# A change to a kernel

A Trainium2 kernel in raw Bass. Each change is traced through the code before it is run; then its result is given, and at the end why.

## The inputs

From the reference program:

~~~python
kernel_name = 'mk_gnn_resnorm_d1_gnn_r8_fbd0d4'
_drawn_inputs = setup_inputs
def setup_inputs(seed: int=0):
    np.random.seed(seed)
    _w = jnp.asarray
    def _rec_inputs():
        import jax
        import jax.numpy as jnp
        _gk = jax.random.key(seed)
        x = -0.0002117 + 1 * jax.random.normal(jax.random.fold_in(_gk, 1), (1250, 1024), jnp.float32)
        src = jax.random.randint(jax.random.fold_in(_gk, 2), (40000,), 0, 1250, jnp.int32)
        dst = jnp.minimum((1250 * jax.random.uniform(jax.random.fold_in(_gk, 3), (40000,)) ** 2.0).astype(jnp.int32), 9999)
        _o = jnp.argsort(dst, stable=True)
        src = src[_o]
        dst = dst[_o]
        return (x, src, dst)
    x, src, dst = _rec_inputs()
    def _L0_gnn_setup():
        import jax, jax.numpy as jnp
        import numpy as np
        N_NODES = 3125
        N_EDGES = 50000
        D = 1024
        def _sage_layer(h, edge_src, edge_dst, deg_inv, W_self, W_neigh, b):
            msg = h[edge_src]
            agg = jax.ops.segment_sum(msg, edge_dst, num_segments=h.shape[0])
            mean = agg * deg_inv[:, None]
            return h @ W_self + mean @ W_neigh + b
        key = jax.random.key(seed)
        ks = jax.random.split(key, 8)
        s = 1.0 / np.sqrt(D)
        return {'x': jax.random.normal(ks[0], (N_NODES, D), dtype=jnp.float32), 'edge_src': jax.random.randint(ks[1], (N_EDGES,), 0, N_NODES, dtype=jnp.int32), 'edge_dst': jax.random.randint(ks[2], (N_EDGES,), 0, N_NODES, dtype=jnp.int32), 'W_self0': jax.random.normal(ks[3], (D, D), dtype=jnp.float32) * s, 'W_neigh0': jax.random.normal(ks[4], (D, D), dtype=jnp.float32) * s, 'b0': jnp.zeros((D,), dtype=jnp.float32), 'W_self1': jax.random.normal(ks[5], (D, D), dtype=jnp.float32) * s, 'W_neigh1': jax.random.normal(ks[6], (D, D), dtype=jnp.float32) * s, 'b1': jnp.zeros((D,), dtype=jnp.float32)}
    _L0_gnn_all = _L0_gnn_setup()
    _L0_gnn_in = {k: v for k, v in _L0_gnn_all.items() if k in ('W_self0', 'W_neigh0', 'b0', 'W_self1', 'W_neigh1', 'b1')}
    del _L0_gnn_all
    return {'x': x, 'src': src, 'dst': dst, 'L0_gnn_W_self0': _L0_gnn_in['W_self0'], 'L0_gnn_W_neigh0': _L0_gnn_in['W_neigh0'], 'L0_gnn_b0': _L0_gnn_in['b0'], 'L0_gnn_W_self1': _L0_gnn_in['W_self1'], 'L0_gnn_W_neigh1': _L0_gnn_in['W_neigh1'], 'L0_gnn_b1': _L0_gnn_in['b1']}
def setup_inputs(seed=0):
    import zlib
    import numpy as np
    out = dict(_drawn_inputs(seed))
    spreads = {'L0_gnn_b0': (0.0, 0.1), 'L0_gnn_b1': (0.0, 0.1)}
    factors = {}
    for name, (base, spread) in spreads.items():
        noise = np.random.default_rng([zlib.crc32(name.encode()), seed]).standard_normal(out[name].shape)
        drawn = base * np.exp(spread * noise) if base else spread * noise
        out[name] = jnp.asarray(drawn.astype(out[name].dtype))
    for name, factor in factors.items():
        out[name] = (out[name] * factor).astype(out[name].dtype)
    return out
~~~

## The kernel

This version passes the check below. Parts that the changes do not touch are left out, as marked.

~~~python
from contextlib import ExitStack
import concourse.bass as bass
from concourse import mybir
ALU = mybir.AluOpType
ACT = mybir.ActivationFunctionType
AX = mybir.AxisListType
F32 = mybir.dt.float32
F16 = mybir.dt.float16
I32 = mybir.dt.int32
U16 = mybir.dt.uint16
RMAX = bass.bass_isa.ReduceOp.max
P = 128
WIN = 24
# ... lines 14 to 19 stand in the diff
    E = src.shape[0]
    TP = 125
    JT = N // TP
    KT = D // P
    HD = D // 2
    GE = CK * TP
    NG = E // GE
    NWIN = -(-N // WIN)
    NPAD = NWIN * WIN
    HN = JT * WIN
    assert N == TP * JT and D == P * KT and E == GE * NG and HD <= 512 and HN <= 512
    CH = [420, 420, N - 840]
    CO = [0, 420, 840]
    DEG = (6, 7, 2)
    SELF = (4, 5, 3)
    BLK = JT * P
# ... lines 36 to 46 stand in the diff
        def sem(name):
            return ctx.enter_context(nc.semaphore(name))
        xz = sb("xz", [P, 2 * JT * D], F16)
        zh = sb("zh", [P, KT + 1, 2, BLK], F16)
        wn = sb("wn", [P, KT + 1, 2, D], F16)
# ... lines 52 to 61 stand in the diff
        ones = sb("ones", [P, P], F32)
        ones16 = sb("ones16", [P, P], F16)
        dinvT = sb("dinvT", [P, JT], F32)
        b0c = sb("b0c", [P, KT], F32)
        b0h = sb("b0h", [P, KT], F32)
        mx = sb("mx", [P, 5 * KT + 16], F32)
# ... lines 68 to 75 stand in the diff
        ps = ctx.enter_context(nc.psum_tensor("ps", [P, 8, 512], F32))
        xT = [xz[:, i * KT * N:(i + 1) * KT * N].rearrange("p (k n) -> p k n", k=KT) for i in range(2)]
        z1 = [xz[0:TP, i * JT * D:(i + 1) * JT * D].rearrange("p (j d) -> p j d", j=JT) for i in range(2)]
        zflat = zh[:].rearrange("p k h n -> p (k h n)")
        xraw = zflat[:, 0:2 * JT * D].bitcast(F32).rearrange("p (j d) -> p j d", j=JT)
        lo, q, hi, dcol, inside = (table[:, i] for i in range(5))
# ... lines 82 to 89 stand in the diff
        h32 = scratch[:, 2 * 3 * 420:4 * 3 * 420].bitcast(F32).rearrange("p (n c) -> p n c", n=3)
# ... lines 91 to 98 stand in the diff
        xres = [wnf[0:TP, 1 + i, :] for i in range(2)]
        ybuf = [wnf[0:TP, 3 + i, :] for i in range(2)]
        obuf = [wnf[0:TP, 5 + i, :] for i in range(2)]
        def raw(w, k, n=1):
            return w[:, k + 1:k + 1 + n].rearrange("p k h d -> p k (h d)").bitcast(F32)
        def bank(b, n=2):
            return ps[:, b:b + n, :].rearrange("p b c -> p (b c)")
        col = {}
        def c(name, rows=P):
            i = col.setdefault(name, len(col))
            assert i < 64, name
            return S[0:rows, i:i + 1]
        edges_in = sem("edges_in")
        x_in = [sem(f"x_in{j}") for j in range(JT)]
        wn0_in = [sem(f"wn0_in{k}") for k in range(KT // 2)]
        w_in = {n: sem(f"{n}_in") for n in ("ws0", "wn1", "ws1")}
# ... lines 115 to 120 stand in the diff
        edges_turned = sem("edges_turned")
        edges_diag = sem("edges_diag")
        edges_spread = sem("edges_spread")
        table_ready = sem("table_ready")
        onehots_made = sem("onehots_made")
        counts_ready = sem("counts_ready")
# ... lines 127 to 129 left out
        sums_done = sem("sums_done")
        win_step = sem("win_step")
        max_done = sem("max_done")
        maxes_ready = sem("maxes_ready")
        max_spread = sem("max_spread")
        scale_ready = sem("scale_ready")
# ... lines 136 to 168 left out
        SPLIT = ["wn0", "ws0", "wn1", "ws1"]
        MC = {"x": 0} | {n: JT + KT * m for m, n in enumerate(SPLIT)}
# ... lines 171 to 179 left out
        def _(sp):
            sp.dma_start(eraw[:, 0, :], dst.rearrange("(g e) -> g e", e=RE)).then_inc(edges_in, 16)
            sp.dma_start(eraw[:, 1, :], src.rearrange("(g e) -> g e", e=RE)).then_inc(edges_in, 16)
# ... lines 183 to 185 left out
            sp.dma_start(b0c[:], b0.rearrange("(f p) -> p f", p=P), allow_slow_non_contiguous=True).then_inc(b0_in, 16)
# ... lines 187 to 193 left out
            sp.dma_start(b1bc, b1.rearrange("(a d) -> a d", a=1).to_broadcast([TP, D])).then_inc(b1_in, 16)
# ... lines 195 to 204 left out
        def _(pool):
            own = [0]
            def link(ins):
                own[0] += 1
                ins.then_inc(pool_step, 1)
                pool.wait_ge(pool_step, own[0])
            link(pool.memset(ones[:], 1.0))
            link(pool.memset(ones16[:], 1.0))
            link(pool.affine_select(out=ident[:], in_=ones[:], compare_op=ALU.is_equal, fill=0.0, base=0,
                                    pattern=[[-1, P]], channel_multiplier=1))
            link(pool.memset(mx[:], 0.0))
            pool.iota(iota_lo[:], [[1, P]], base=0, channel_multiplier=0,
# ... lines 217 to 222 stand in the diff
                if not first:
                    pool.wait_ge(counts_added, s)
                pool.wait_ge(counts_copied, s + 1)
                apart(pool)
                a = A32[0:TP, :, bass.ds(base, WIN // 2)]
                pool.tensor_tensor(a, a, stage32[0:TP, r], ALU.add).then_inc(counts_added, 1)
            def ring(i):
                _, bases = nc.values_load_multi_w_load_instructions(
                    base_i[0:1, bass.ds(RING * i, RING)], engines=[pool.engine], min_val=0,
                    max_val=(NPAD - WIN) // 2, skip_runtime_bounds_check_because="clamped where it is computed")
                for r in range(RING):
                    add(RING * i + r, r, isinstance(i, int) and i == 0 and r == 0, bases[r])
# ... lines 235 to 244 stand in the diff
            with pool.Fori(EARLY // RING, (EARLY + 4 * GT) // RING) as i:
                ring(i)
            spread(3)
            with pool.Fori((EARLY + 4 * GT) // RING, NG // RING) as i:
                ring(i)
            with pool.If(nwin > 1):
                with pool.Fori(1, nwin) as w:
                    with pool.Fori(0, NG // RING) as i:
                        for r in range(RING):
                            add(w * NG + RING * i + r, r, False, w * (WIN // 2))
# ... lines 255 to 257 left out
            def residual(i):
                for r in range(2):
                    pool.wait_ge(x_again[r], 16 * (i + 1))
                    pool.tensor_tensor(xres[r], xres[r], b1bc, ALU.add).then_inc(xb_ready, 1)
            with pool.Fori(0, IT) as i:
                residual(i)
        @block.tensor
        def _(pe):
            pe.wait_ge(consts_ready, 2)
            for t in range(2):
                pe.wait_ge(edges_float, t + 1)
                for b in range(GR * CK):
                    ins = pe.transpose(ps[0:TP, 6 + t, b * NR:(b + 1) * NR], ef[:, t, b * TP:(b + 1) * TP],
# ... lines 271 to 288 stand in the diff
                    pe.wait_ge(table_ready, 1)
                if j >= 3:
                    pe.wait_ge(panel_out, j - 2)
                for k in range(KT):
                    b, o = divmod(k * P, 512)
                    ins = pe.transpose(ps[:, 2 * (j % 3) + b, o:o + TP], xraw[0:TP, j, k * P:(k + 1) * P],
                                       ident[0:TP, 0:TP])
                ins.then_inc(panel_ready, 1)
            def panel(i, r, lhs, w, layer):
                t = 2 * i + r
                pe.wait_ge(panel_out, (1 + layer) * JT + t - 1)
                if layer == 1 and isinstance(t, int) and t == 1:
# ... lines 301 to 311 stand in the diff
                        for b in bs:
                            for half in range(2):
                                ins = pe.matmul(ps[0:TP, 2 * r + half, :], lhs(a, k, t),
# ... lines 315 to 317 left out
                ins.then_inc(panel_ready, 1)
            def node_tiles(lhs, w, layer):
                for r in range(2):
                    panel(0, r, lhs, w, layer)
                with pe.Fori(1, IT - 1 + layer) as i:
                    for r in range(2):
                        panel(i, r, lhs, w, layer)
                if layer == 0:
                    for r in range(2):
                        panel(IT - 1, r, lhs, w, layer)
            pe.wait_ge(table_ready, 1)
            nwin = pe.value_load(nwin_i[0:1, 0:1], min_val=1, max_val=NWIN)
            pe.wait_ge(panel_out, JT)
# ... lines 331 to 339 stand in the diff
                for k in range(KT):
                    for a, b in ((0, 0), (0, 1), (1, 0)):
                        pe.matmul(ps[:, SELF[n], 0:CH[n]], ws[:, k, a, bass.ds(f * P, P)],
                                  xT[b][:, k, CO[n]:CO[n] + CH[n]],
                                  start=(k == 0 and a == 0 and b == 0), stop=(k == KT - 1 and a == 1))
            def neighbour_part(f, n):
                for j in range(JT):
                    for a in range(2):
                        ins = pe.matmul(ps[:, n, 0:CH[n]], zflat[0:TP, bass.ds((2 * f + 2 + a) * BLK + j * P, P)],
                                        AF[0:TP, j, CO[n]:CO[n] + CH[n]],
                                        start=(j == 0 and a == 0), stop=(j == JT - 1 and a == 1))
                ins.then_inc(unit_ready, 1)
            pe.wait_ge(w_low, 2 * KT)
            pe.wait_ge(counts_copied, nwin * NG)
# ... lines 354 to 358 left out
            for t in range(JT):
                for j in range(JT):
                    ins = pe.matmul(ps[0:TP, 6, t:t + 1], AF[0:TP, j, t * TP:(t + 1) * TP], ones16[0:TP, 0:1],
                                    start=(j == 0), stop=(j == JT - 1))
            ins.then_inc(deg_ready, 1)
            neighbour_part(0, 0)
            pe.wait_ge(dinv_diag, 1)
            for n in range(3):
                for t in range(4 * n, min(4 * n + 4, JT)):
                    ins = pe.matmul(ps[:, DEG[n], (t % 4) * TP:(t % 4 + 1) * TP], ones[0:TP, :], dp[:, t, :],
                                    start=True, stop=True)
                ins.then_inc(dinv_spread, 1)
# ... lines 371 to 381 left out
            def tile(i, r, first):
# ... lines 383 to 397 left out
                for j in range(JT):
                    for b in range(2):
                        for half in range(2):
                            ins = pe.matmul(ps[0:TP, g + 2 + half, :], AF[0:TP, j, bass.ds(t * TP, TP)],
                                            z1[b][:, j, half * HD:(half + 1) * HD],
                                            start=(j == 0 and b == 0), stop=(j == JT - 1 and b == 1))
                ins.then_inc(out_ready, 1)
            tile(0, 0, True)
            tile(0, 1, True)
            with pe.Fori(1, IT) as i:
# ... lines 408 to 410 left out
        def _(act):
            def take(s, r, banks):
                act.wait_ge(counts_ready, s + 1)
                if not (isinstance(s, int) and s < RING):
                    act.wait_ge(counts_added, s - RING + 1)
                act.activation(stage[0:TP, r], ps[0:TP, 8 - banks + r % banks, 0:HN].rearrange("p (j w) -> p j w", j=JT),
                               ACT.Copy).then_inc(counts_copied, 1)
            act.wait_ge(consts_ready, 2)
            for j in range(JT):
                act.wait_ge(x_in[j], 16)
# ... lines 421 to 430 stand in the diff
                act.wait_ge(panel_ready, j + 1)
# ... lines 432 to 439 stand in the diff
                    act.wait_ge(sums_done, JT + n + 1)
            def split(name, k):
                n = SPLIT.index(name)
                if name != "wn0":
                    act.wait_ge(w_low, n * KT + k)
                w, wr, _ = WN[name]
# ... lines 446 to 454 stand in the diff
                act.wait_ge(w_in["ws0"], 16 * KT // 2)
                act.activation(wn[:, KT, 0, :], raw(ws, k).rearrange("p k d -> p (k d)"), ACT.Abs,
                               accum_out=mx[:, MC["ws0"] + k:MC["ws0"] + k + 1]).then_inc(sums_done, 1)
                act.wait_ge(sums_done, JT + KT // 2 + k + 1)
            def panels(i, layer, splits=None, sums=False):
# ... lines 460 to 468 stand in the diff
                    act.wait_ge(panel_ready, (1 + layer) * JT + t + 1)
                    p = bank(2 * r)[0:TP]
                    if layer == 0:
                        act.activation(z0out(0, t), p.rearrange("p (f c) -> p f c", f=KT), ACT.Copy,
                                       scale=2.0 ** -13).then_inc(high_ready, 1)
# ... lines 474 to 485 stand in the diff
                with act.Fori(1, nwin) as w:
                    with act.Fori(0, NG // RING) as i:
                        for r in range(RING):
                            take(w * NG + RING * i + r, r, RING)
# ... lines 490 to 502 left out
            act.wait_ge(scale_ready, 4)
# ... lines 504 to 510 left out
            act.wait_ge(scale_ready, 5)
            with act.Fori(0, 2) as i:
                panels(i, 1)
            act.wait_ge(scale_ready, 6)
# ... lines 515 to 517 left out
            def finish(i, r, first):
# ... lines 519 to 524 left out
                act.activation(obuf[r], ybuf[r], ACT.Identity, bias=ln[0:TP, r, 3:4],
                               scale=ln[0:TP, r, 2:3]).then_inc(o_ready, 1)
# ... lines 527 to 530 left out
            with act.Fori(1, IT) as i:
# ... lines 532 to 536 left out
        def _(dve):
            own = [0]
            def link(ins):
# ... lines 540 to 586 stand in the diff
                step(dve.tensor_scalar(tmp, qv, 0.0, None, ALU.is_ge))
                step(dve.scalar_tensor_tensor(tmp, qv, float(WIN), tmp, ALU.is_lt, ALU.mult))
                step(dve.tensor_tensor(qv, qv, hiv, ALU.add))
                step(dve.tensor_tensor(qv, qv, tmp, ALU.mult))
                step(dve.tensor_scalar(qv, qv, -1.0, None, ALU.add))
# ... lines 592 to 599 stand in the diff
                                      None, ALU.is_equal)
                    ins = dve.tensor_scalar(qhot[0:TP, r, k, :], iota_q[0:TP, :], q[0:TP, b, bass.ds(row, 1)],
                                            None, ALU.is_equal)
                ins.then_inc(onehots_made, 1)
            def pow2(name, source):
                link(dve.tensor_scalar(c("t_" + name), source, 2.0 ** -40, None, ALU.max))
                link(dve.tensor_scalar(c("p_" + name).bitcast(I32), c("t_" + name).bitcast(I32), 0x7F800000, None,
                                       ALU.bitwise_and))
                link(dve.reciprocal(c("r_" + name), c("p_" + name)))
            def scale(name):
                n = ORDER.index(name)
                dve.wait_ge(max_spread, n + 1)
                pow2(name, c("all" + name))
                ins = dve.tensor_scalar(c("s_" + name), c("r_" + name), 8192.0, None, ALU.mult)
                own[0] += 1
                ins.then_inc(dve_step, 1)
                dve.wait_ge(dve_step, own[0])
            def signal(s):
                dve.sem_inc(s, 1)
            def tensor_max(name, n, cols):
                dve.tensor_reduce(c("max" + name), mx[:, cols:cols + n], AX.X, ALU.max).then_inc(maxes_ready, 1)
            def wmax(name, k):
                dve.wait_ge(w_in[name], 16 * KT // 2)
                dve.tensor_reduce(mx[:, bass.ds(MC[name] + k // 2, 1)],
                                  WN[name][1][:, bass.ds(k + 1, 2)].rearrange("p k h d -> p (k h d)").bitcast(F32),
                                  AX.X, ALU.max, apply_absolute_value=True).then_inc(max_done, 1)
            def lsplit(name, k):
                n = SPLIT.index(name)
                dve.wait_ge(w_high, n * KT + k + 1)
                w, wr, _ = WN[name]
                dve.scalar_tensor_tensor(w[:, bass.ds(k, 1), 1, :].rearrange("p k d -> p (k d)"),
                                         wr[:, bass.ds(k + 1, 1)].rearrange("p k h d -> p (k h d)").bitcast(F32),
                                         c("s_" + name),
                                         w[:, bass.ds(k, 1), 0, :].rearrange("p k d -> p (k d)"),
                                         ALU.mult, ALU.subtract).then_inc(w_low, 1)
            def xlow(j):
                dve.wait_ge(high_ready, j + 1)
                dve.scalar_tensor_tensor(xT[1][:, :, j * TP:(j + 1) * TP],
# ... lines 638 to 669 stand in the diff
                if layer == 0:
                    dve.scalar_tensor_tensor(zh[0:TP, 1:KT + 1, 1, bass.ds(t * P, P)],
                                             p.rearrange("p (f c) -> p f c", f=KT), 2.0 ** -13,
                                             zh[0:TP, 1:KT + 1, 0, bass.ds(t * P, P)],
                                             ALU.mult, ALU.subtract).then_inc(panel_out, 1)
                else:
# ... lines 676 to 703 stand in the diff
                    dve.wait_ge(onehots_made, w * NG)
                    n_step = [0]
                    def step(ins):
                        n_step[0] += 1
                        ins.then_inc(win_step, 1)
                        dve.wait_ge(win_step, (w - 1) * 7 + n_step[0])
# ... lines 710 to 718 stand in the diff
            mul("bound", "p_x", "pw", 4.0)
            dve.wait_ge(max_spread, ORDER.index("b0") + 1)
            link(dve.tensor_tensor(c("bound"), c("bound"), c("allb0"), ALU.add))
            pow2("h", c("bound"))
            link(dve.tensor_scalar(c("s_h"), c("r_h"), 2.0 ** 14, None, ALU.mult))
# ... lines 724 to 727 left out
            link(dve.tensor_scalar(b0h[:], b0c[:], c("s_h"), None, ALU.mult))
            low(JT - 1, 1, 0)
            dve.wait_ge(counts_added, nwin * NG)
            dve.tensor_copy(AF[0:TP], A[0:TP]).then_inc(A_ready, 1)
# ... lines 732 to 734 left out
            dve.tensor_tensor(dp, dinvT[0:TP].rearrange("p (j a) -> p j a", a=1).to_broadcast([TP, JT, TP]),
                              ident[0:TP, 0:TP].rearrange("p (a n) -> p a n", a=1).to_broadcast([TP, JT, TP]),
                              ALU.mult).then_inc(dinv_diag, 1)
# ... lines 738 to 743 left out
            def hlow(f, n):
                dve.wait_ge(h_high, 3 * f + n + 1)
                dve.tensor_tensor(zflat[:, bass.ds((2 * f + 1) * BLK + CO[n], CH[n])], h32[:, n, 0:CH[n]],
                                  zflat[:, bass.ds(2 * f * BLK + CO[n], CH[n])], ALU.subtract).then_inc(h_low, 1)
                dve.tensor_reduce(hmx[:, bass.ds(3 * f + n, 1)], h32[:, n, 0:CH[n]], AX.X,
                                  ALU.max).then_inc(hmax_done, 1)
            def unit(f, n):
                v = 3 * f + n
                dve.wait_ge(unit_ready, v + 1)
                dve.tensor_tensor(pre[:, n, 0:CH[n]], ps[:, n, 0:CH[n]], dinvbc[:, CO[n]:CO[n] + CH[n]],
                                  ALU.mult).then_inc(dsum, 1)
                dve.wait_ge(dsum, v + 1)
                dve.scalar_tensor_tensor(pre[:, n, 0:CH[n]], ps[:, SELF[n], 0:CH[n]], c("cs"), pre[:, n, 0:CH[n]],
                                         ALU.mult, ALU.add).then_inc(pre_ready, 1)
# ... lines 758 to 769 left out
            dve.wait_ge(max_done, 2 * (KT // 2))
            tensor_max("wn1", KT // 2, MC["wn1"])
            scale("wn1")
            signal(scale_ready)
            with dve.Fori(3, KT - 1) as f:
                units(f)
                for k in range(2):
                    lsplit("wn1", 2 * f - 6 + k)
# ... lines 778 to 780 left out
            dve.tensor_reduce(c("maxh"), hmx[:], AX.X, ALU.max).then_inc(maxes_ready, 1)
            dve.wait_ge(max_spread, ORDER.index("h") + 1)
            pow2("hs", c("allh"))
            link(dve.tensor_scalar(c("s_z1"), c("r_hs"), 2.0 ** -10, None, ALU.mult))
            signal(scale_ready)
# ... lines 786 to 801 stand in the diff
                g = 4 * (1 - r)
                y = ybuf[r]
                dve.wait_ge(xb_ready, t + 1)
                dve.wait_ge(out_ready, t + 1)
                if not first:
                    dve.wait_ge(o_ready, t - 1)
                dve.scalar_tensor_tensor(y, bank(g + 2)[0:TP], dinvT[0:TP, bass.ds(t, 1)], xres[r],
                                         ALU.mult, ALU.add).then_inc(y_part, 1)
                dve.wait_ge(y_part, t + 1)
                dve.scalar_tensor_tensor(y, bank(g)[0:TP], c("cs1", TP), y, ALU.mult, ALU.add).then_inc(y_ready, 1)
                dve.wait_ge(y_ready, t + 1)
                for h in range(2):
                    ins = dve.bn_stats(st[0:TP, r, 6 * h:6 * h + 6], y[:, h * HD:(h + 1) * HD])
                ins.then_inc(stat_ready, 1)
# ... lines 816 to 819 left out
                dve.tensor_scalar(ln[0:TP, r, 0:1], mv[0:TP, r, 1:2], 1e-5, None, ALU.add).then_inc(var_ready, 1)
# ... lines 821 to 823 left out
                dve.scalar_tensor_tensor(ln[0:TP, r, 3:4], mv[0:TP, r, 0:1], -1.0, ln[0:TP, r, 2:3],
                                         ALU.mult, ALU.mult).then_inc(shift_ready, 1)
# ... lines 826 to 847 left out
~~~

## The check

Each version is built for the chip and then run in the instruction-level simulator with its race detector on. The run must end, and the outputs must be finite and agree with the reference within bounds. A version can fail by a data race, a semaphore race, a deadlock, NaN or inf, wrong values, a read of memory that it has not written, or a refusal by the build. The simulator fills memory that was never written with NaN and refuses most reads of bytes that still belong to an earlier tile. The race detector takes semaphore waits and drains, with what follows from them, as order. Queue order serves between TensorE's matmuls and transposes, except in the row-tile case below; on another engine it does not order a compute instruction's write after an earlier compute instruction's read, whatever the distance. It also counts as data races, when nothing orders them, two engines on one PSUM bank and 32-partition quadrant, reads included; two matmuls from different row tiles of one tiling mode into one bank and quadrant; and two Pool instructions in which different Q7 cores both read or both write the same 16 partitions, the cores being counted from each operand's start partition. A wait on an engine's compute instruction covers its earlier compute instructions. Most reads of SBUF or PSUM bytes last written under another tensor's name are refused, padding included.

## Change 1, to the kernel above

~~~diff
--- before.py
+++ after.py
@@ -14,6 +14,7 @@
 CK = 2
 GR = 2
 RING = 4
+HOT = 8
 ZK = 2 * P
 def gnn_kernel(nc, x, src, dst, Wn0, Ws0, b0, Wn1, Ws1, b1, out):
     N, D = x.shape
@@ -36,11 +37,12 @@
     RE = GR * GE
     NR = NG // GR
     GT = NG // JT
-    EARLY = GT
+    EARLY = HOT
+    LATE = NG - EARLY - (JT - 1) * GT
     GK = GT // KT
     IT = JT // 2
     SAME = 7
-    assert GT == GK * KT and GT % RING == 0 and NR * RE == E and SAME * GE <= 2048 - 2 * (GE - 1) + GE
+    assert GT == GK * KT and GT % HOT == 0 and LATE % HOT == 0 and 0 < LATE <= GT and NR * RE == E and SAME * GE <= 2048 - 2 * (GE - 1) + GE
     with ExitStack() as ctx:
         def sb(name, shape, dt):
             return ctx.enter_context(nc.sbuf_tensor(name, shape, dt))
@@ -52,10 +54,10 @@
         ws = sb("ws", [P, KT + 1, 2, D], F16)
         A = sb("A", [P, JT, NPAD], U16)
         scratch = sb("scratch", [P, 5120], F16)
-        lohot = sb("lohot", [P, RING, CK, P], F16)
+        lohot = sb("lohot", [P, HOT, CK, P], F16)
         table = sb("table", [P, 5, GR * CK, NR], F32)
-        basebc = sb("basebc", [P, GR, NR], F32)
-        base_i = sb("base_i", [1, GR * NR], I32)
+        basebc = sb("basebc", [P, NG], F32)
+        base_i = sb("base_i", [1, NG], I32)
         iota_lo = sb("iota_lo", [P, P], F16)
         iota_q = sb("iota_q", [P, HN], F16)
         ident = sb("ident", [P, P], F32)
@@ -68,8 +70,8 @@
         hmx = sb("hmx", [P, 3 * KT], F32)
         S = sb("S", [P, 64], F32)
         nwin_i = sb("nwin_i", [1, 2], I32)
-        SG = sb("SG", [P, 4, GR], F32)
-        fl = sb("fl", [P, 6], F32)
+        SG = sb("SG", [P, 2, GR], F32)
+        fl = sb("fl", [P, 8], F32)
         st = sb("st", [P, 2, 12], F32)
         mv = sb("mv", [P, 2, 2], F32)
         ln = sb("ln", [P, 2, 4], F32)
@@ -82,8 +84,8 @@
         dinvbc = table[:].rearrange("p a k g -> p (a k g)")[:, 0:N]
         AF = A[:].bitcast(F16)
         A32 = A[:].bitcast(I32)
-        QH = RING * CK * HN
-        qhot = scratch[:, 0:QH].rearrange("p (s c n) -> p s c n", s=RING, c=CK)
+        QH = HOT * CK * HN
+        qhot = scratch[:, 0:QH].rearrange("p (s c n) -> p s c n", s=HOT, c=CK)
         stage = scratch[:, QH:QH + RING * HN].bitcast(U16).rearrange("p (s j w) -> p s j w", s=RING, j=JT)
         stage32 = scratch[:, QH:QH + RING * HN].bitcast(I32).rearrange("p (s j w) -> p s j w", s=RING, j=JT)
         pre = scratch[:, 0:2 * 3 * 420].bitcast(F32).rearrange("p (n c) -> p n c", n=3)
@@ -91,8 +93,9 @@
         dp = scratch[0:TP, 0:2 * N].bitcast(F32).rearrange("p (j n) -> p j n", j=JT)
         eraw = xz[0:NR, 0:4 * RE].bitcast(I32).rearrange("p (t e) -> p t e", t=2)
         ef = xz[0:NR, 4 * RE:8 * RE].bitcast(F32).rearrange("p (t e) -> p t e", t=2)
-        NF = GR * NR + 2 * GR
-        eb = xz[0:NR, 8 * RE:8 * RE + 2 * NF].bitcast(F32)
+        eb = xz[0:NR, 8 * RE:8 * RE + 4 * NG].bitcast(F32).rearrange("p (a g h) -> p a g h", a=2, h=GR)
+        lt = xz[:, 8 * RE + 4 * NG:8 * RE + 10 * NG].bitcast(F32).rearrange("p (a g) -> p a g", a=3)
+        gflag = lt[:, 2]
         unread = xz[:, 16 * D:17 * D]
         wnf = wn[:].rearrange("p k h d -> p k (h d)").bitcast(F32)
         b1bc = wnf[0:TP, 0, :]
@@ -115,6 +118,7 @@
         b0_in = sem("b0_in")
         b1_in = sem("b1_in")
         consts_ready = sem("consts_ready")
+        A_zeroed = sem("A_zeroed")
         dve_step = sem("dve_step")
         pool_step = sem("pool_step")
         edges_float = sem("edges_float")
@@ -217,6 +221,7 @@
                       allow_small_or_imprecise_dtypes=True).then_inc(consts_ready, 1)
             pool.iota(iota_q[:], [[1, HN]], base=0, channel_multiplier=0,
                       allow_small_or_imprecise_dtypes=True).then_inc(consts_ready, 1)
+            pool.memset(A32, 0).then_inc(A_zeroed, 1)
             pool.wait_ge(table_ready, 1)
             nwin = pool.value_load(nwin_i[0:1, 0:1], min_val=1, max_val=NWIN)
             def add(s, r, first, base):
@@ -235,10 +240,9 @@
             def spread(n):
                 pool.wait_ge(maxes_ready, n + 1)
                 pool.partition_all_reduce(c("all" + ORDER[n]), c("max" + ORDER[n]), P, RMAX).then_inc(max_spread, 1)
-            ring(0)
-            ring(1)
             spread(0)
-            with pool.Fori(2, EARLY // RING) as i:
+            pool.wait_ge(A_zeroed, 1)
+            for i in range(EARLY // RING):
                 ring(i)
             spread(1)
             spread(2)
@@ -271,18 +275,19 @@
                                        ident[0:NR, 0:NR])
                 ins.then_inc(edges_turned, 1)
             pe.wait_ge(edges_diag, 1)
-            pe.matmul(ps[:, 5, 0:NF], ones[0:NR, :], eb[:, 0:NF], start=True, stop=True).then_inc(
-                edges_spread, 1)
-            def count(s, r, banks):
+            pe.matmul(ps[:, 5, 0:2 * NG], ones[0:NR, :], eb.rearrange("p a g h -> p (a g h)"), start=True,
+                      stop=True).then_inc(edges_spread, 1)
+            def count(s, r, slot, banks):
                 pe.wait_ge(onehots_made, s + 1)
                 if not (isinstance(s, int) and s < banks):
                     pe.wait_ge(counts_copied, s - banks + 1)
                 for k in range(CK):
-                    ins = pe.matmul(ps[0:TP, 8 - banks + r % banks, 0:HN], lohot[0:TP, r, k, 0:TP], qhot[0:TP, r, k, :],
+                    ins = pe.matmul(ps[0:TP, 8 - banks + r, 0:HN], lohot[0:TP, slot, k, 0:TP],
+                                    qhot[0:TP, slot, k, :],
                                     start=(k == 0), stop=(k == CK - 1))
                 ins.then_inc(counts_ready, 1)
             for s in range(EARLY):
-                count(s, s % RING, 2)
+                count(s, s % 2, s % HOT, 2)
             for j in range(JT):
                 pe.wait_ge(x_in[j], 16)
                 if j == 2:
@@ -301,11 +306,11 @@
                     pe.wait_ge(pre_ready, 3 * KT)
                 for k in range(KT):
                     if layer == 0:
+                        for g in range(k * GK, (k + 1) * GK):
+                            if not (isinstance(t, int) and t == JT - 1 and g >= LATE):
+                                count(EARLY + t * GT + g, g % RING, g % HOT, RING)
                         if isinstance(i, int) and t == 0:
                             pe.wait_ge(w_low, k + 1)
-                        for g in range(GK):
-                            if not (isinstance(t, int) and t == JT - 1):
-                                count(EARLY + t * GT + k * GK + g, (k * GK + g) % RING, RING)
                     elif isinstance(i, int) and t == 0:
                         pe.wait_ge(h_low, 3 * (k + 1))
                     for a, bs in ((0, (0, 1)), (1, (0,))):
@@ -331,9 +336,9 @@
             node_tiles(lambda a, k, t: xT[a][:, k, bass.ds(t * TP, TP)], wn, 0)
             with pe.If(nwin > 1):
                 with pe.Fori(1, nwin) as w:
-                    with pe.Fori(0, NG // RING) as i:
-                        for r in range(RING):
-                            count(w * NG + RING * i + r, r, RING)
+                    with pe.Fori(0, NG // HOT) as i:
+                        for r in range(HOT):
+                            count(w * NG + HOT * i + r, r % RING, r, RING)
             def self_part(f, n):
                 if not isinstance(f, int):
                     pe.wait_ge(pre_ready, 3 * f + n - 2)
@@ -421,10 +426,7 @@
                 act.activation(unread[0:TP], xraw[0:TP, j, :], ACT.Abs,
                                accum_out=mx[0:TP, j:j + 1]).then_inc(sums_done, 1)
                 act.wait_ge(sums_done, j + 1)
-                if j in (5, 6, 7):
-                    for s in range(4 * (j - 5), 4 * (j - 4)):
-                        take(s, s % RING, 2)
-            for s in range(12, EARLY):
+            for s in range(EARLY):
                 take(s, s % RING, 2)
             act.wait_ge(scale_ready, 1)
             for j in range(JT):
@@ -432,8 +434,8 @@
                 act.activation(xT[0][:, :, j * TP:(j + 1) * TP],
                                bank(2 * (j % 3)).rearrange("p (k n) -> p k n", n=P)[:, :, 0:TP],
                                ACT.Copy, scale=c("s_x")).then_inc(high_ready, 1)
-                if j in (2, 4, 6, 9):
-                    n = (2, 4, 6, 9).index(j)
+                if j in (2, 4, 6, 7):
+                    n = (2, 4, 6, 7).index(j)
                     act.wait_ge(wn0_in[n], 16)
                     act.activation(wn[:, KT, 0, :], raw(ws, 2 * n + 1).rearrange("p k d -> p (k d)"), ACT.Abs,
                                    accum_out=mx[:, MC["wn0"] + 2 * n + 1:MC["wn0"] + 2 * n + 2]).then_inc(sums_done, 1)
@@ -446,9 +448,6 @@
                 act.activation(w[:, bass.ds(k, 1), 0, :].rearrange("p k d -> p (k d)"),
                                wr[:, bass.ds(k + 1, 1)].rearrange("p k h d -> p (k h d)").bitcast(F32),
                                ACT.Copy, scale=c("s_" + name)).then_inc(w_high, 1)
-            act.wait_ge(scale_ready, 2)
-            for k in range(KT):
-                split("wn0", k)
             def z0out(a, t):
                 return zh[0:TP, 1:KT + 1, a, bass.ds(t * P, P)]
             def row_sums(k):
@@ -460,9 +459,17 @@
                 for r in range(2):
                     t = 2 * i + r
                     for g in range(GT):
-                        if layer == 0 and not (isinstance(t, int) and t == JT - 1):
+                        if layer == 0 and isinstance(t, int) and t == 0 and g % GK == 0:
+                            for k in range(0 if g == 0 else g // GK + 1, min(g // GK + 2, KT)):
+                                split("wn0", k)
+                        if layer == 0 and not (isinstance(t, int) and t == JT - 1 and g >= LATE):
                             take(EARLY + t * GT + g, g % RING, RING)
-                        if splits and g in (3, 9):
+                        if splits == "ws0":
+                            if g == 7:
+                                split(splits, 2 * i - 4 + r)
+                            if isinstance(t, int) and t == JT - 1 and g in (3, 5):
+                                split(splits, KT - 3 + g // 2)
+                        elif splits and g in (3, 9):
                             split(splits, 4 * i - 8 + 2 * r + g // 6)
                         if sums and g % 4 == 3:
                             row_sums(4 * r + g // 4)
@@ -474,12 +481,13 @@
                     else:
                         act.activation(z1[0][:, bass.ds(t, 1), :].rearrange("p j d -> p (j d)"), p, ACT.Copy,
                                        scale=c("s_z1", TP)).then_inc(high_ready, 1)
+            act.wait_ge(scale_ready, 2)
             panels(0, 0)
             panels(1, 0, sums=True)
             act.wait_ge(scale_ready, 3)
             with act.Fori(2, 4) as i:
                 panels(i, 0, "ws0")
-            panels(4, 0)
+            panels(4, 0, "ws0")
             act.wait_ge(table_ready, 1)
             nwin = act.value_load(nwin_i[0:1, 0:1], min_val=1, max_val=NWIN)
             with act.If(nwin > 1):
@@ -540,47 +548,51 @@
                 own[0] += 1
                 ins.then_inc(dve_step, 1)
                 dve.wait_ge(dve_step, own[0])
-            link(dve.memset(A[:].bitcast(I32), 0))
             dve.wait_ge(edges_in, 32)
             for t in range(2):
                 dve.tensor_copy(ef[:, t, :], eraw[:, t, :]).then_inc(edges_float, 1)
             dve.wait_ge(edges_float, 2)
             rows = ef[:, 0, :].rearrange("p (h e) -> p h e", h=GR)
-            least, base, top, span = (SG[0:NR, i] for i in range(4))
+            least, top = SG[0:NR, 0], SG[0:NR, 1]
             link(dve.tensor_reduce(least, rows, AX.X, ALU.min))
             link(dve.tensor_reduce(top, rows, AX.X, ALU.max))
-            R = 1.5 * 2.0 ** 23
-            link(dve.tensor_scalar(base, least, 0.5, -0.25, ALU.mult, ALU.add))
-            link(dve.tensor_scalar(base, base, R, -R, ALU.add, ALU.add))
-            link(dve.tensor_scalar(base, base, 2.0, float(NPAD - WIN), ALU.mult, ALU.min))
-            link(dve.tensor_tensor(span, top, base, ALU.subtract))
             dve.wait_ge(consts_ready, 2)
-            for h in range(GR):
-                dve.tensor_scalar(eb[:, h * NR:(h + 1) * NR], ident[0:NR, 0:NR], base[:, h:h + 1], None, ALU.mult)
-            dve.tensor_scalar(eb[:, GR * NR:GR * NR + GR], span, float(WIN), None, ALU.is_ge)
-            dve.tensor_tensor(eb[:, GR * NR + GR:NF], top, least, ALU.is_equal).then_inc(edges_diag, 1)
+            for m in range(2):
+                for h in range(GR):
+                    ins = dve.tensor_scalar(eb[:, m, :, h], ident[0:NR, 0:NR], SG[0:NR, m, h:h + 1], None, ALU.mult)
+            ins.then_inc(edges_diag, 1)
             dve.wait_ge(edges_turned, 2)
             lov, hiv, dv = lo[0:TP], hi[0:TP], dcol[0:TP]
             srcp = ps[0:TP, 7, 0:GR * CK * NR].rearrange("p (k g) -> p k g", k=GR * CK)
             dstp = ps[0:TP, 6, 0:GR * CK * NR].rearrange("p (k g) -> p k g", k=GR * CK)
             dve.tensor_copy(dv, dstp)
             link(dve.tensor_scalar(lov, srcp, 1.0 / TP, 0.5 / TP - 0.5, ALU.mult, ALU.add))
+            R = 1.5 * 2.0 ** 23
             link(dve.tensor_scalar(hiv, lov, R, -R, ALU.add, ALU.add))
             dve.scalar_tensor_tensor(lov, hiv, -float(TP), srcp, ALU.mult, ALU.add)
             link(dve.tensor_scalar(hiv, hiv, float(WIN), 1.0, ALU.mult, ALU.add))
             dve.wait_ge(edges_spread, 1)
-            flags = ps[:, 5, GR * NR:NF].rearrange("p (a h) -> p a h", a=2)
-            link(dve.tensor_reduce(fl[:, 0:2], flags, AX.X, ALU.add))
-            dve.tensor_scalar(fl[:, 2:3], fl[:, 0:1], 1.0, None, ALU.is_lt)
-            link(dve.tensor_scalar(fl[:, 3:4], fl[:, 1:2], float(SAME), None, ALU.is_lt))
-            link(dve.tensor_tensor(fl[:, 4:5], fl[:, 2:3], fl[:, 3:4], ALU.mult))
-            dve.tensor_scalar(nwin_i[0:1, 0:1], fl[0:1, 4:5], -float(NWIN - 1), float(NWIN), ALU.mult, ALU.add)
-            link(dve.tensor_scalar(basebc[:].rearrange("p h g -> p (h g)"), ps[:, 5, 0:GR * NR], fl[:, 4:5], None,
-                                   ALU.mult))
-            dve.tensor_scalar(base_i[:].rearrange("p (g h) -> p h g", h=GR), basebc[0:1], 0.5, None,
-                              ALU.mult).then_inc(table_ready, 1)
+            link(dve.tensor_copy(lt[:, 0:2].rearrange("p a g -> p (a g)"), ps[:, 5, 0:2 * NG]))
+            least, top = lt[:, 0], lt[:, 1]
+            base = basebc[:]
+            link(dve.tensor_scalar(base, least, 0.5, -0.25, ALU.mult, ALU.add))
+            dve.tensor_tensor(gflag, top, least, ALU.is_equal)
+            link(dve.tensor_scalar(base, base, R, -R, ALU.add, ALU.add))
+            dve.tensor_reduce(fl[:, 1:2], gflag, AX.X, ALU.add)
+            link(dve.tensor_scalar(base, base, 2.0, float(NPAD - WIN), ALU.mult, ALU.min))
+            link(dve.tensor_tensor(gflag, top, base, ALU.subtract))
+            link(dve.tensor_reduce(fl[:, 0:1], gflag, AX.X, ALU.max))
+            link(dve.tensor_tensor(gflag[:, 1:NG], top[:, 0:NG - 1], least[:, 1:NG], ALU.is_gt))
+            link(dve.tensor_reduce(fl[:, 2:3], gflag[:, 1:NG], AX.X, ALU.max))
+            dve.tensor_scalar(fl[:, 3:4], fl[:, 0:1], float(WIN), None, ALU.is_lt)
+            link(dve.tensor_scalar(fl[:, 4:5], fl[:, 1:2], float(SAME), None, ALU.is_lt))
+            link(dve.tensor_tensor(fl[:, 5:6], fl[:, 3:4], fl[:, 4:5], ALU.mult))
+            link(dve.tensor_tensor(fl[:, 6:7], fl[:, 5:6], fl[:, 2:3], ALU.is_gt))
+            dve.tensor_scalar(nwin_i[0:1, 0:1], fl[0:1, 6:7], -float(NWIN - 1), float(NWIN), ALU.mult, ALU.add)
+            link(dve.tensor_scalar(base, base, fl[:, 6:7], None, ALU.mult))
+            dve.tensor_scalar(base_i[:], basebc[0:1], 0.5, None, ALU.mult).then_inc(table_ready, 1)
             def find_q(step):
-                bb = basebc[0:TP].rearrange("p h (c g) -> p h c g", c=1).to_broadcast([TP, GR, CK, NR])
+                bb = basebc[0:TP].rearrange("p (g h c) -> p h c g", h=GR, c=1).to_broadcast([TP, GR, CK, NR])
                 qv = q[0:TP]
                 step(dve.tensor_tensor(qv.rearrange("p (h c) g -> p h c g", h=GR),
                                        dv.rearrange("p (h c) g -> p h c g", h=GR), bb, ALU.subtract))
@@ -592,8 +604,8 @@
             tmp = inside[0:TP]
             find_q(link)
             def onehots(s, r, row):
-                if not (isinstance(s, int) and s < RING):
-                    dve.wait_ge(counts_ready, s - RING + 1)
+                if not (isinstance(s, int) and s < HOT):
+                    dve.wait_ge(counts_ready, s - HOT + 1)
                 for k in range(CK):
                     b = (r % GR) * CK + k
                     dve.tensor_scalar(lohot[0:TP, r, k, :], iota_lo[0:TP, :], lo[0:TP, b, bass.ds(row, 1)],
@@ -638,32 +650,34 @@
                                          bank(2 * (j % 3)).rearrange("p (k n) -> p k n", n=P)[:, :, 0:TP],
                                          c("s_x"), xT[0][:, :, j * TP:(j + 1) * TP],
                                          ALU.mult, ALU.subtract).then_inc(panel_out, 1)
-            for s in range(12):
-                onehots(s, s % RING, s // GR)
-            dve.wait_ge(sums_done, JT)
-            tensor_max("x", JT, 0)
-            for s in range(12, EARLY):
-                onehots(s, s % RING, s // GR)
-            scale("x")
-            signal(scale_ready)
-            for n in range(KT // 2):
-                xlow(2 * n)
-                xlow(2 * n + 1)
+            def ahead(s0, n):
+                for s in range(s0, s0 + n):
+                    onehots(s, s % HOT, s // GR)
+            def max_wn0(n):
                 dve.wait_ge(wn0_in[n], 16)
                 dve.tensor_reduce(mx[:, MC["wn0"] + 2 * n:MC["wn0"] + 2 * n + 1],
                                   raw(ws, 2 * n).rearrange("p k d -> p (k d)"),
                                   AX.X, ALU.max, apply_absolute_value=True).then_inc(max_done, 1)
-            for j in range(KT, JT):
+            ahead(0, EARLY)
+            dve.wait_ge(sums_done, JT)
+            tensor_max("x", JT, 0)
+            ahead(EARLY, 2)
+            scale("x")
+            signal(scale_ready)
+            for j in range(JT):
                 xlow(j)
-            dve.wait_ge(max_done, KT // 2)
-            dve.wait_ge(sums_done, JT + KT // 2)
-            tensor_max("wn0", KT, MC["wn0"])
-            dve.wait_ge(b0_in, 16)
-            dve.tensor_reduce(c("maxb0"), b0c[:], AX.X, ALU.max, apply_absolute_value=True).then_inc(maxes_ready, 1)
+                for n in {1: (0,), 3: (1,), 5: (2, 3)}.get(j, ()):
+                    max_wn0(n)
+                if j == 6:
+                    dve.wait_ge(max_done, KT // 2)
+                    dve.wait_ge(sums_done, JT + KT // 2)
+                    tensor_max("wn0", KT, MC["wn0"])
+                    dve.wait_ge(b0_in, 16)
+                    dve.tensor_reduce(c("maxb0"), b0c[:], AX.X, ALU.max,
+                                      apply_absolute_value=True).then_inc(maxes_ready, 1)
+            ahead(EARLY + 2, HOT - 2)
             scale("wn0")
             signal(scale_ready)
-            for k in range(KT):
-                lsplit("wn0", k)
             def low(t, r, layer):
                 dve.wait_ge(high_ready, (1 + layer) * JT + t + 1)
                 p = bank(2 * r)[0:TP]
@@ -676,28 +690,43 @@
                     dve.scalar_tensor_tensor(z1[1][:, bass.ds(t, 1), :].rearrange("p j d -> p (j d)"), p,
                                              c("s_z1", TP), z1[0][:, bass.ds(t, 1), :].rearrange("p j d -> p (j d)"),
                                              ALU.mult, ALU.subtract).then_inc(panel_out, 1)
-            def groups(i, extra, layer=0):
-                for r in range(2):
-                    t = 2 * i + r
-                    for g in range(GT):
-                        if layer == 0 and not (isinstance(t, int) and t == JT - 1):
-                            onehots(EARLY + t * GT + g, g % RING, (EARLY + t * GT) // GR + g // GR
-                                    if isinstance(t, int) else EARLY // GR + t * (GT // GR) + g // GR)
-                        if g == (2 if layer == 0 else 0) and not (isinstance(i, int) and t == 0):
-                            low(t - 1, 1 - r, layer)
-                        if g in (6, 12):
-                            extra(i, 2 * r + g // 6 - 1)
             def nothing(i, m):
                 pass
-            groups(0, nothing)
-            groups(1, nothing)
+            def z_tile(i, r, extra=nothing):
+                t = 2 * i + r
+                first = isinstance(t, int) and t == 0
+                for g in range(GT):
+                    if first and g % GK == 0:
+                        lsplit("wn0", g // GK)
+                    if not (first and g % GK or isinstance(t, int) and t == JT - 1 and g >= LATE):
+                        n = HOT + g // GK if first else g
+                        onehots(EARLY + t * GT + n, n % HOT, EARLY // GR + t * (GT // GR) + n // GR)
+                    if g == 6 and not first:
+                        low(t - 1, 1 - r, 0)
+                    if g % 2:
+                        extra(t, g)
+            for t in range(4):
+                z_tile(t // 2, t % 2)
             dve.wait_ge(sums_done, JT + KT // 2 + KT)
             tensor_max("ws0", KT, MC["ws0"])
             scale("ws0")
             signal(scale_ready)
+            def split_ws0(t, g):
+                if g == 11:
+                    lsplit("ws0", t - 4)
+                if isinstance(t, int) and t == JT - 1 and g in (13, 15):
+                    lsplit("ws0", KT - 8 + g // 2)
             with dve.Fori(2, 4) as i:
-                groups(i, lambda i, m: lsplit("ws0", 4 * i - 8 + m))
-            groups(4, nothing)
+                for r in range(2):
+                    z_tile(i, r, split_ws0)
+            for r in range(2):
+                z_tile(JT // 2 - 1, r, split_ws0)
+            def groups(i, extra):
+                for r in range(2):
+                    if not (isinstance(i, int) and i == 0 and r == 0):
+                        low(2 * i + r - 1, 1 - r, 1)
+                    for m in range(2):
+                        extra(i, 2 * r + m)
             nwin = dve.value_load(nwin_i[0:1, 0:1], min_val=1, max_val=NWIN)
             with dve.If(nwin > 1):
                 with dve.Fori(1, nwin) as w:
@@ -710,9 +739,9 @@
                     step(dve.tensor_scalar(basebc[:], basebc[:], float(WIN), None, ALU.add))
                     find_q(step)
                     apart(dve)
-                    with dve.Fori(0, NG // RING) as i:
-                        for r in range(RING):
-                            onehots(w * NG + RING * i + r, r, i * (RING // GR) + r // GR)
+                    with dve.Fori(0, NG // HOT) as i:
+                        for r in range(HOT):
+                            onehots(w * NG + HOT * i + r, r, i * (HOT // GR) + r // GR)
             def mul(o, a, b, f=1.0):
                 link(dve.scalar_tensor_tensor(c(o), c(a), f, c(b), ALU.mult, ALU.mult))
             link(dve.tensor_tensor(c("pw"), c("p_wn0"), c("p_ws0"), ALU.add))
@@ -786,16 +815,16 @@
             mul("ca1", "p_h", "p_wn1", 2.0 ** -17)
             mul("ca1", "ca1", "p_hs")
             link(dve.tensor_scalar(dinvT[0:TP], dinvT[0:TP], c("ca1", TP), None, ALU.mult))
-            groups(0, nothing, 1)
-            groups(1, lambda i, m: wmax("ws1", 2 * m), 1)
+            groups(0, nothing)
+            groups(1, lambda i, m: wmax("ws1", 2 * m))
             dve.wait_ge(max_done, 3 * (KT // 2))
             tensor_max("ws1", KT // 2, MC["ws1"])
             scale("ws1")
             signal(scale_ready)
             mul("cs1", "p_h", "p_ws1", 2.0 ** -27)
             with dve.Fori(2, 4) as i:
-                groups(i, lambda i, m: lsplit("ws1", 4 * i - 8 + m), 1)
-            groups(4, nothing, 1)
+                groups(i, lambda i, m: lsplit("ws1", 4 * i - 8 + m))
+            groups(4, nothing)
             low(JT - 1, 1, 1)
             def finish(i, r, first):
                 t = 2 * i + r
~~~

### Trace

**1. The hunks, in order.**
- HOT=8 is new. EARLY goes from 16 to 8, and LATE = 160-8-9*16 = 8.
- `lohot`/`qhot` get eight slots; `stage` keeps four and moves to start at QH.
- `basebc`, `SG`, `fl`, `eb` are reshaped; `lt`/`gflag` are new in `xz`.
- `A_zeroed` is new: the memset of A moves from DVE to Pool.
- Pool runs `spread(0)` before `ring(0)`, `ring(1)`.
- PE `count` takes separate bank and slot indices, the spread matmul is 320 wide, and counts move before the `w_low` wait.
- ACT takes 0..7 after the x loop. The wn0 splits are interleaved in tile 0, and ws0 is split over tiles 4..9.
- DVE gets a new table calculation, `ahead`, `max_wn0`, `z_tile`, `split_ws0`, and a shorter `groups`.

**2. Shapes and space.** N=1250, JT=10, KT=8, NG=160, NR=80, GT=16, GK=2, HN=240, IT=5. The assert gives 16%8=0, 8%8=0, 0<8<=16. QH = 8*2*240 = 3840, plus stage 960 = 4800 of 5120. SBUF per partition: xz 40960, zh 46080, wn and ws 73728, A 25440, scratch 10240, lohot 4096, table 6400, basebc and base_i 1280, iotas 736, ident/ones/ones16 1280, and about 900 in small tensors. The sum is about 211140, below about 212,800. It fits.

**3. New xz views.** `eb` covers fp16 elements 4000..4640, which is 320 floats = 2*80*2. `lt` covers 4640..5600, which is 480 floats = 3*160. The matmul writes `ps[:, 5, 0:320]`, within one bank. `link(dve.tensor_copy(lt[:, 0:2]...` writes least and top on all partitions after `edges_spread`. `gflag` is written before each reduce, with a `link` between. ACT overwrites this area with xT[0] only after scale_ready 1, which DVE signals after those links. Column (g,h) holds group 2g+h, matching `(g h c)` in `find_q`.

**4. A zeroed on Pool.** Could an add read A before the memset finishes? `pool.wait_ge(A_zeroed, 1)` stands before the first ring, and no other engine's printed line touches A until `AF`. Closed.

**5. Start-up ring.** Pool's `spread(0)` needs maxes_ready 1. DVE gives it after onehots 0..7, which have no counts wait, and sums_done 10, which ACT reaches on `x_in` alone. PE count(2) waits for counts_copied 1 until ACT leaves that loop. DVE's onehots 8 and 9 need counts_ready 1 and 2, which PE gives without a copy. ACT take(4) needs counts_added 1, available after `spread(0)`. No cycle.

**6. x panels.** DVE after j=6 waits for sums_done 14. ACT's fourth wn0 sum is at j=7, which needs PE transpose 7, gated by panel_out 5; DVE has already given 7. Closed.

**7. Banks.** Early counts use banks 6 and 7 on both sides. In tiles, s=8+16t+g gives bank 4+g%4, and `take` reads the same. At s=10, bank 6 was last used by s=6, and the wait is counts_copied 7. Banks 4 and 5 from transpose 8 are freed by `pe.wait_ge(panel_out, JT)`.

**8. Tile 0.** ACT splits 0 and 1 at g=0, 2 at g=2, and 7 at g=12. DVE alternates lsplit(m) with onehots 16+m, the latter waiting for counts_ready 9+m. PE at k counts 8+2k and 9+2k, then waits for w_low k+1. At k=4, s=17 needs onehots(17), made after lsplit(1). At k=7, s=22 and 23 need lsplit(7), thus split 7, after take(19); that was counted at k=5. No cycle.

**9. A middle tile.** At t=1 DVE makes 24..29, then `low(0)` waits for high_ready 11. Panel 0's counts through 23 are already made, so PE finishes it and ACT copies it. Slots are s%8, with counts_ready s-7 guarding reuse. Closed.

**10. ws0 splits on ACT.** The lines are `if g == 7: split(splits, 2 * i - 4 + r)` and, at t=9, `g in (3, 5): split(splits, KT - 3 + g // 2)`. By hand:
- i=2: k=0 (t=4), k=1 (t=5).
- i=3: k=2 (t=6), k=3 (t=7).
- i=4, r=0: k=4 (t=8), at g=7.
- i=4, r=1 (t=9): g=3 gives k=5+1=6, g=5 gives k=7, and g=7 gives k=8-4+1=5.

So on ACT's queue the order in the last tile is 6, 7, 5. Does `split` tolerate it? It begins with `act.wait_ge(w_low, n * KT + k)` with n=1, so split 6 waits for w_low 14.

**11. Who can raise w_low to 14?** wn0 gave 8. DVE's `if g == 11: lsplit("ws0", t - 4)` gives k=0..4 in tiles 4..8, making 13. The fourteenth is lsplit(5) at t=9, g=11, beginning with `dve.wait_ge(w_high, n * KT + k + 1)` = 14. w_high stands at 8 from wn0 plus 5 from ws0 splits 0..4, that is 13. The fourteenth increment comes from whichever split ACT issues next, and that is split 6, held on w_low 14. Split 5 is queued behind it.

**12. Can another increment break it?** `t` is a Python int in `panels(4, 0, "ws0")`, so the branch is taken. Every printed w_low increment is in `lsplit`, and DVE's later ones (6, 7, wn1, ws1) stand behind lsplit(5) in its queue. The w_high increment is in `split` on ACT. The cycle is ACT split 6 -> DVE lsplit 5 -> w_high 14 -> ACT.

**13. Rest of the queues.** ACT stops at g=3 after take(155), while PE, Pool and DVE wait behind it; Pool's later adds need copies ACT no longer makes. DVE's order 5, 6, 7 at g=11, 13, 15 is itself right. The layer-1 `groups` keeps `low` for t-1 and the final `low(JT - 1, 1, 1)`; its split calls keep the old k formula.

**14. Weighing.** Table, ring, banks and space close. The wait cycle in tile 9 depends on no timing and no data, so it is met on every schedule. No earlier race or bad read was found. The forecast is that the run will stop with ACT at w_low 14 and DVE unable to get past w_high 14.

Verdict before the run: it deadlocks (chance of passing: 3 in 100).

### Result

The version deadlocked.

~~~text
DeadlockException: Deadlock detected!
simulate(): machine quiescent with 9 timeline(s) still parked — deadlock:
  Core 0: DVE waits for ACT, ACT waits for DVE.
  The program has branches, so an instruction said to be still to come may never run.
  Core 0: DVE is stuck at I-6135 (TensorScalarPtr, kernel.py:642): w_high (Sem143) is 13 and must be >= 14. ACT I-3955 (Activation, kernel.py:448) would add 1, but ACT is stuck at it; 8 more instructions would add to it.
  Core 0: ACT is stuck at I-3955 (Activation, kernel.py:448): w_low (Sem144) is 13 and must be >= 14. DVE I-6135 (TensorScalarPtr, kernel.py:642) would add 1, but DVE is stuck at it; 8 more instructions would add to it.
  Core 0: SP is stuck at I-80 (DMACopy, kernel.py:180): unit_ready (Sem150) is 0 and must be >= 24. PE I-1804 (Matmult, kernel.py:353) would add 1, but comes 192 instructions after I-1609, where PE is stuck; 5 more instructions would add to it.
  Core 0: PE is stuck at I-1609 (RegisterAlu, just before kernel.py:347): w_low (Sem144) is 13 and must be >= 16. DVE I-6135 (TensorScalarPtr, kernel.py:642) would add 1, but DVE is stuck at it; 8 more instructions would add to it.
  Core 0: PL is stuck at I-316 (EventSemaphore, just before kernel.py:233): counts_copied (Sem131) is 156 and must be >= 157. ACT I-3958 (Activation, kernel.py:421) would add 1, but comes
~~~

## Trying a fix

Steps 10 to 12 found this fault: ACT stands at `w_low` 13 for 14 in `split` 6, and DVE at `w_high` 13 for 14 in `lsplit` 5. ACT's splits 6 and 7 must follow split 5, as DVE orders them. The message breaks off in Pool's line.

~~~diff
--- before.py
+++ after.py
@@ -468,6 +468,6 @@
                             if g == 7:
                                 split(splits, 2 * i - 4 + r)
-                            if isinstance(t, int) and t == JT - 1 and g in (3, 5):
-                                split(splits, KT - 3 + g // 2)
+                            if isinstance(t, int) and t == JT - 1 and g in (13, 15):
+                                split(splits, KT - 8 + g // 2)
                         elif splits and g in (3, 9):
                             split(splits, 4 * i - 8 + 2 * r + g // 6)
~~~

ACT now issues split 5 at g=7, then 6 at g=13 and 7 at g=15, all after take 159, in DVE's order. Split 5 needs `w_low` 13, which stands; each `lsplit` then releases the next split, up to 16. Panel 9 needs `panel_out` 18, already reachable through `low(7)`. No space or count changes. The main risk is a later fault in layer 1 or the scratch reuse that the stop hid. Chance of passing: 88 in 100.

The patched version passed the check.

The pass confirms the order of the splits and rules out, on this check, the later fault that the forecast feared; the patched version was not run on a chip. The patch cures the fault: split 5 now precedes 6 and 7, in DVE's order. It gives up having splits 6 and 7 between the takes of tile 9. The formula in the other branch of `panels`, `4 * i - 8 + 2 * r + g // 6`, gives the same order as DVE's `4 * i - 8 + m` for ws1. ACT's calls that split wn1 and ws1 stand in left-out lines, so for them only the pass shows that nothing more needs mending on this check.

## Why change 1 failed

The rule comes from the code's own waits: for every tensor but wn0, `split` k waits for as many `lsplit`s as come before piece k through `act.wait_ge(w_low, n * KT + k)`, and `lsplit` k waits for k+1 splits of its tensor, so both engines must take the pieces of such a tensor in ascending order. Before the change, `4 * i - 8 + 2 * r + g // 6` on ACT and `4 * i - 8 + m` on DVE kept it.

A chip would hang too (not run): the Trainium skill's page on debugging hangs lists an unsatisfiable set of semaphore waits as a cause.

The trace in hindsight. The forecast was right, and by the real cause: steps 10 and 11 decided it. Step 13's stop "after take(155)" agrees with counts_copied at 156.

Step 9 is false in "DVE makes 24..29, then `low(0)`": `onehots` stands before `if g == 6 and not first`, so 24..30 are made first. Onehots 30 needs counts_ready 23, which panel 0's own counts give, so the finding is unaffected. Step 8 is loose in "s=22 and 23 need lsplit(7)": onehots 22 follows `lsplit(6)`, and only 23 needs `lsplit(7)`; the queue still closes. Step 5 is inexact in "on `x_in` alone": `act.wait_ge(consts_ready, 2)` stands before that loop too, but Pool raises that count before it waits for any other engine.

The failing run reached tile 9, so the start-up, x-panel and tile-0 queues of steps 5, 6 and 8 did not hang. That it was built and run also settles that the space of step 2 suffices, and the pass of the patched version shows that no later fault was hidden from this check.

To carry over. When two engines work on the same numbered pieces, list the piece numbers in issue order on both engines, peeled trips included. Where each wait is a count computed from the piece number, as in `split` and `lsplit`, a piece issued ahead of its predecessor can wait on itself through the other engine.
